# A change to a kernel

A Trainium2 kernel in raw Bass. Each change is traced through the code before it is run; then its result is given, and at the end why.

## The inputs

From the reference program:

~~~python
kernel_name = 'mk_perceiver_d2_seqx_r4_be23e5'
~~~

The reference program's inputs, by name, type and shape:

~~~text
x: float32 [32, 32, 256]
ctx_1024: float32 [32, 257, 256]
L0_xattn_w_q: float32 [256, 256]
L0_xattn_w_k: float32 [256, 256]
L0_xattn_w_v: float32 [256, 256]
L0_xattn_w_o: float32 [256, 256]
L0_xattn_b_o: float32 [256]
L0_attn_norm_w: float32 [256]
L0_attn_W_in: float32 [1024, 256]
L0_attn_conv_w: float32 [512, 1, 4]
L0_attn_conv_b: float32 [512]
L0_attn_W_x: float32 [192, 512]
L0_attn_W_dt: float32 [512, 64]
L0_attn_b_dt: float32 [512]
L0_attn_A_log: float32 [512, 64]
L0_attn_Dp: float32 [512]
L0_attn_W_out: float32 [256, 512]
L0_ffn_g1: float32 [256]
L0_ffn_g2: float32 [256]
L0_ffn_Wq: float32 [256, 256]
L0_ffn_Wkc: float32 [64, 256]
L0_ffn_Wvc: float32 [64, 256]
L0_ffn_Wo: float32 [256, 256]
L0_ffn_Wr: float32 [8, 256]
L0_ffn_expert_bias: float32 [8]
L0_ffn_sW1: float32 [256, 256]
L0_ffn_sW2: float32 [256, 256]
L0_ffn_sW3: float32 [256, 256]
L0_ffn_eW1: float32 [8, 256, 256]
L0_ffn_eW2: float32 [8, 256, 256]
L0_ffn_eW3: float32 [8, 256, 256]
L1_attn_Wq: float32 [256, 256]
L1_attn_Wk: float32 [256, 256]
L1_attn_Wv: float32 [256, 256]
L1_attn_conv_q: float32 [256, 4]
L1_attn_conv_k: float32 [256, 4]
L1_attn_conv_v: float32 [256, 4]
L1_attn_W_init: float32 [1, 16, 16, 16]
L1_attn_ln_gamma: float32 [16]
L1_attn_ln_beta: float32 [16]
L1_attn_Wg: float32 [256, 256]
L1_attn_Wo: float32 [256, 256]
L1_ffn_gate_w: float32 [256, 8]
L1_ffn_gate_b: float32 [8]
L1_ffn_w1: float32 [8, 256, 512]
L1_ffn_b1: float32 [8, 512]
L1_ffn_w2: float32 [8, 512, 256]
L1_ffn_b2: float32 [8, 256]
~~~

## The kernel

This version passes the check below. Parts that the changes do not touch are left out, as marked.

~~~python
from contextlib import ExitStack
import concourse.bass as bass
import numpy as np
from concourse import mybir
ALU = mybir.AluOpType
ACT = mybir.ActivationFunctionType
AX = mybir.AxisListType
F32 = mybir.dt.float32
BF16 = mybir.dt.bfloat16
U32 = mybir.dt.uint32
P = 128
B = 32
L = 32
T = B * L
D = 256
DC = D // P
HALF = 512
NH = T // HALF
TT = T // P
SK = 257
XH = 16
DK = D // XH
# ... lines 23 to 29 left out
BIG = 1e30
# ... lines 31 to 50 left out
class Sems:
    def __init__(self, nc, ctx, first):
        self.nc, self.ctx, self.made, self.base = nc, ctx, {}, {}
        self.count = {}
        for stage, n, means in NORMS:
            if stage >= first:
                for kind, events in (("in", 1), ("mean", means), ("xc", means), ("sq", NH), ("var", NH), ("sd", NH), ("rec", NH), ("bc", NH),
                                     ("out", NH if means else NH * DC)):
                    self.add(f"{n}_{kind}", f"norm_{kind}", events)
        for stage, n, groups, a, d in DENSE:
            if stage >= first:
                for kind, events in (("mm", groups), ("ev_a", a), ("ev_d", d)):
                    self.add(f"{n}_{kind}", f"dense_{kind}", events)
        for stage, shared, n, events in SHARED:
            if stage >= first:
                self.add(n, shared, events)
    def add(self, name, shared, events):
# ... lines 68 to 75 left out
    def at(self, name, n):
        return self[name], self.base.get(name, (name, 0))[1] + n
class Chain:
    def __init__(self, eng, sem):
        self.eng, self.sem, self.n = eng, sem, 0
    def link(self, ins):
        self.n += 1
        ins.then_inc(self.sem, 1)
        self.eng.wait_ge(self.sem, self.n)
    def step(self, ins):
        self.n += 1
        ins.then_inc(self.sem, 1)
    def sync(self):
        self.eng.wait_ge(self.sem, self.n)
def build(nc, A, out, first=0, last=5):
    ctx = ExitStack()
    with ctx:
        S = Sems(nc, ctx, first)
        ar = ctx.enter_context(nc.sbuf_tensor("arena", [P, 51 * 1024], F32))
        ps = ctx.enter_context(nc.psum_tensor("ps", [P, 8, HALF], F32))
        dist = nc.dram_tensor("dist", (3, T, 87), F32, kind="Internal").ap()
        def view(off, *shape):
            n = int(np.prod(shape))
            v = ar[:, off:off + n]
            if len(shape) == 1:
                return v
            names = "abcd"[:len(shape)]
            return v.rearrange(f"p ({' '.join(names)}) -> p {' '.join(names)}", **dict(zip(names, shape)))
        def bview(off, *shape):
            n = int(np.prod(shape))
            v = ar[:, off:off + (n + 1) // 2].bitcast(BF16)
            if len(shape) == 1:
                return v
            names = "abcd"[:len(shape)]
            return v.rearrange(f"p ({' '.join(names)}) -> p {' '.join(names)}", **dict(zip(names, shape)))
# ... lines 111 to 113 left out
        EXTRA = 46 * K + 64
# ... lines 115 to 119 left out
        identb = bview(CONST + 428, P)
# ... lines 121 to 125 left out
        def load(sp, name, *pairs, shared=None):
            if shared:
                S.add(name, shared, 16 * len(pairs))
# ... lines 129 to 133 left out
        def dense_pe(pe, name, groups, owners, banks):
            nb = len(banks)
            for g, (rows, pairs) in enumerate(groups):
# ... lines 137 to 139 left out
                for k, (lhsT, rhs) in enumerate(pairs):
# ... lines 141 to 166 left out
        def norm_act(act, name, src, sq, eps_n, rms=False):
# ... lines 168 to 174 left out
            for h in range(NH):
                act.wait_ge(*S.at(f"{name}_var", h + 1))
                nc.scalar.activation(n_sd[:, 4 * h:4 * h + 4], ps[:, h, 4 * h:4 * h + 4], ACT.Sqrt,
                                     bias=eps[:, eps_n:eps_n + 1]).then_inc(S[f"{name}_sd"], 1)
        def norm_dve(ch, name, src, xc, dst, rms=False, gain=None):
            dve = ch.eng
            if not rms:
                for h in range(NH):
                    dve.wait_ge(*S.at(f"{name}_mean", h + 1))
                    sl = slice(h * HALF, (h + 1) * HALF)
                    nc.vector.tensor_tensor(xc[:, :, sl], src[:, :, sl],
                                            ps[:, h:h + 1, :].broadcast_to([P, DC, HALF]),
                                            ALU.subtract).then_inc(S[f"{name}_xc"], 1)
# ... lines 188 to 191 left out
            for h in range(NH):
                dve.wait_ge(*S.at(f"{name}_bc", h + 1))
                sl = slice(h * HALF, (h + 1) * HALF)
# ... lines 195 to 204 left out
        x0 = dict(
            wq=view(20 * K, DC, D), wk=view(20 * K + 512, DC, D), wv=view(21 * K, DC, D), wo=view(21 * K + 512, DC, D),
            bo=view(22 * K, DC),
            slope=bview(22 * K + 16, 4, P), pos=bview(22 * K + 16 + 256, SK + 1),
# ... lines 209 to 214 left out
            plast=view(12 * K, 4, B), pick=view(12 * K + 128, 2, P), own=view(12 * K + 384, L),
# ... lines 216 to 227 left out
        def x_loads(sp):
            load(sp, "ld_x", (x0["wq"], A["L0_xattn_w_q"]), (x0["wk"], A["L0_xattn_w_k"]),
                 (x0["wv"], A["L0_xattn_w_v"]), (x0["wo"], A["L0_xattn_w_o"]), (x0["bo"], A["L0_xattn_b_o"]), (x0["cl"], A["ctx_lastT"]),
                 *((x0["slope32"][r:r + 6], A["c_slope"]) for r in (0, 64)), *((x0["pos32"][r:r + 6], A["c_pos"]) for r in (0, 64)),
                 (x0["pick"], A["c_pick"]), (x0["own"], A["c_own"]), shared="loads")
# ... lines 233 to 240 left out
        def x_pe(pe):
# ... lines 242 to 269 left out
            def scores(b, j):
# ... lines 271 to 274 left out
                for c in range(DC):
                    for k in range(2):
                        g, r = 2 * c + k, slice(64 * k, 64 * k + 64)
                        nc.tensor.matmul(ps[:, g, 0:SK], x0["qb"][j][r, g * P:(g + 1) * P], x0["kT"][j][r, c, :],
                                         start=True, stop=False)
                    for k in range(2):
                        g, r = 2 * c + k, slice(64 * k, 64 * k + 6)
# ... lines 282 to 329 left out
        def x_act(act):
            act.wait_ge(*S.at("ld_const", dma_n["ld_const"]))
            norm_act(act, "xn", Xn, Xo, 0)
            def keys(b, j):
                act.wait_ge(*S.at("x_k", b + 1))
                nc.scalar.copy(x0["kT"][j], ps[:, 4:6, 0:SK]).then_inc(S["x_kev"], 1)
            def exps(b, j):
                act.wait_ge(*S.at("x_max", b + 1))
                for g in range(4):
                    nc.scalar.activation(x0["p"][j][:, g, :], ps[:, g, 0:SK], ACT.Exp,
                                         bias=x0["st"][j][:, 0, g:g + 1],
                                         accum_out=x0["st"][j][:, 1, g:g + 1]).then_inc(S["x_exp"], 1)
            def turned(b):
                act.wait_ge(*S.at("x_pt", 2 * b + 1))
                act.wait_ge(*S.at("x_or", b + 1))
                nc.scalar.copy(x0["pT"][:, 0, :], ps[:, 4, :]).then_inc(S["x_pt0ev"], 1)
            keys(0, 0)
            exps(0, 0)
            with act.Fori(0, B // 2 - 1) as i:
                b = 2 * i
                keys(b + 1, 1)
                turned(b)
                exps(b + 1, 1)
                keys(b + 2, 0)
                turned(b + 1)
                exps(b + 2, 0)
            keys(B - 1, 1)
            turned(B - 2)
            exps(B - 1, 1)
            turned(B - 1)
        def x_dve(ch):
# ... lines 361 to 370 left out
            ch.link(nc.vector.tensor_reduce(x0["par"], hmask.rearrange("p (a i) -> p i a", i=2), AX.X, ALU.add))
            nc.vector.tensor_copy(x0["vl"].rearrange("p c b -> p (c b)"), ps[:, 0, 0:DC * B]).then_inc(S["x_vlast"], 1)
            for r in (slice(0, 6), slice(64, 70)):
# ... lines 374 to 387 left out
            def outs(b):
# ... lines 389 to 395 left out
                nc.vector.scalar_tensor_tensor(out=Xo[:, :, bass.ds(b * L, L)], in0=two[:, :, 0, :], scalar=x0["par"][:, 0:1],
                                               in1=om, op0=ALU.mult, op1=ALU.add).then_inc(S["x_or"], 1)
# ... lines 398 to 416 left out
            for g in range(4):
                nc.vector.tensor_tensor(x0["spread"][:, g], x0["plast"][:, g, :].unsqueeze(2).broadcast_to([P, B, L]),
                                        x0["own"].unsqueeze(1).broadcast_to([P, B, L]), ALU.mult).then_inc(S["x_spread"], 1)
            outs(B - 1)
            dve.wait_ge(*S.at("x_vlast", 1))
            for g in range(4):
                c, h = g // 2, g % 2
                dve.wait_ge(*S.at("x_last", g + 1))
                ch.link(nc.vector.tensor_tensor(
# ... lines 426 to 428 left out
                nc.vector.tensor_tensor(half(Xo, c, h), half(Xo, c, h), half(x0["last"], c, h),
                                        ALU.add).then_inc(S["x_whole"], 1)
            for g in range(4):
                m, h = g // 2, g % 2
                dve.wait_ge(*S.at("xw_mm", g + 1))
                ch.link(nc.vector.scalar_tensor_tensor(out=half(xT, m, h), in0=ps[:, g, :], scalar=x0["bo"][:, m:m + 1],
                                                       in1=half(xT, m, h), op0=ALU.add, op1=ALU.add))
# ... lines 436 to 479 left out
        m_diag = view(EXTRA, IC, KW, P)
# ... lines 481 to 484 left out
        TAIL = EXTRA + 2048
# ... lines 486 to 506 left out
        def m_load(sp):
# ... lines 508 to 513 left out
            with nc.allow_non_contiguous_dma(reason="the bias as one row"):
# ... lines 515 to 580 left out
        def m_pe(pe):
# ... lines 582 to 587 left out
            def product(bank, rows, pairs, done):
                for k, (lhsT, rhs) in enumerate(pairs):
# ... lines 590 to 647 left out
            def spread(n, weights, g, t, u):
# ... lines 649 to 651 left out
                for jj in range(2):
                    r = slice(32 * (2 * u + jj), 32 * (2 * u + jj) + 32)
# ... lines 654 to 704 left out
        def m_act(act):
            act.wait_ge(*S.at("ld_m0", dma_n["ld_m0"]))
            for c in range(IC):
                for j in range(KW):
                    nc.scalar.activation(m_diag[:, c, j, :], ident, ACT.Copy,
                                         scale=m_cw[:, c, j:j + 1]).then_inc(S["m_taps"], 1)
# ... lines 711 to 716 left out
            for h in range(NH):
                for c in range(IC):
                    g = IC * h + c
                    act.wait_ge(*S.at("mc_mm", g + 1))
                    nc.scalar.activation(half(m_u, c, h), ps[:, g, :], ACT.Silu,
                                         bias=m_cb1[:, c:c + 1]).then_inc(S["mc_ev_a"], 1)
                act.wait_ge(*S.at("m_dtmm", h + 1))
                nc.scalar.copy(m_dt[0:64, h * HALF:(h + 1) * HALF], ps[0:64, IC * h, :]).then_inc(S["m_dtev"], 1)
                act.wait_ge(*S.at("m_cmm", h + 1))
                per = PAIRS // NH
                for s in range(SEQS):
                    r = slice(NS * s, NS * s + NS)
                    nc.scalar.copy(m_C[r, h * per * L * SEQS:(h + 1) * per * L * SEQS]
# ... lines 730 to 732 left out
                nc.scalar.copy(m_Btok[:, 4 * h:4 * h + 4].rearrange("p q n -> p (q n)"),
# ... lines 734 to 740 left out
                nc.scalar.activation(m_e[:, 4 * h:4 * h + 4], m_e[:, 4 * h:4 * h + 4], ACT.Exp, scale=-1.0).then_inc(S["m_e"], 1)
# ... lines 742 to 746 left out
            nc.scalar.copy(m_EA, ps[:, 3, :]).then_inc(S["m_eaev"], 1)
            def decay(g, t, u):
                act.wait_ge(*S.at("m_use", fill_x(g, t, u) + 1))
                nc.scalar.activation(m_xa[:, u, t % 2], m_xa[:, u, t % 2], ACT.Exp, scale=-1.0).then_inc(S["m_dec"], 1)
            def keep(n):
                v = n // YB
                act.wait_ge(*S.at("m_y", n + 1))
                if v >= 2 and n % YB == 0:
                    act.wait_ge(*S.at(f"m_yk{v % 2}", 32 * (v // 2)))
                nc.scalar.copy(m_ys[:, v % 2, n % YB, :], ps[:, 6 + n % 2, :]).then_inc(S["m_yev"], 1)
            for g in range(GROUPS):
                for t in range(L):
# ... lines 759 to 761 left out
                    if L * g + t >= 2:
                        keep(L * g + t - 2)
            for n in range(L * GROUPS - 2, L * GROUPS):
                keep(n)
        LOG1P = (1.0, -0.49999982118, 0.33332559466, -0.24987269938, 0.19890744985, -0.16105680168,
                 0.12418411672, -0.08244141191, 0.04147793353, -0.01340739243, 0.00203021383)
        def m_dve(ch):
# ... lines 769 to 778 left out
            ch.link(nc.vector.tensor_reduce(two, ident.rearrange("p (j r) -> p r j", r=32)[:, 0:SEQS, :], AX.X, ALU.add))
            nc.vector.tensor_copy(m_sel, two.unsqueeze(2).broadcast_to([P, SEQS, NS])).then_inc(S["m_selok"], 1)
            for h in range(NH):
                e, p = (v[:, 4 * h:4 * h + 4] for v in (m_e, m_p))
                dve.wait_ge(*S.at("m_e", h + 1))
                ch.link(nc.vector.tensor_scalar(p, e, LOG1P[-1], None, ALU.mult))
                for k in range(len(LOG1P) - 2, 0, -1):
                    ch.link(nc.vector.scalar_tensor_tensor(out=p, in0=p, scalar=LOG1P[k], in1=e,
                                                           op0=ALU.add, op1=ALU.mult))
                nc.vector.scalar_tensor_tensor(out=p, in0=p, scalar=LOG1P[0], in1=e,
                                               op0=ALU.add, op1=ALU.mult).then_inc(S["m_log"], 1)
# ... lines 790 to 801 left out
            def state(g, t, u):
# ... lines 803 to 810 left out
                nc.vector.tensor_tensor(m_h[:, u, t % 2], m_xa[:, u, t % 2], ps[:, ring(n):ring(n) + 2, :],
                                        ALU.add).then_inc(S["m_use"], 1)
# ... lines 813 to 819 left out
            for h in range(NH):
                for c in range(IC):
                    dve.wait_ge(*S.at("m_yT", IC * h + c + 1))
                    nc.vector.scalar_tensor_tensor(out=half(m_yg, c, h), in0=half(m_u, c, h),
                                                   scalar=m_dp[:, c:c + 1], in1=ps[:, 4 * h + c, :],
                                                   op0=ALU.mult, op1=ALU.add).then_inc(S["my_ev"], 1)
            dve.wait_ge(*S.at("m_res", 1))
            for g in range(4):
                m, h = g % 2, g // 2
                dve.wait_ge(*S.at("mo_mm", g + 1))
                ch.link(nc.vector.tensor_tensor(half(xT, m, h), half(xT, m, h), ps[:, g, :], ALU.add))
        def m_pool(pool):
# ... lines 832 to 834 left out
            nc.gpsimd.tensor_tensor(xT, xT, U[1], ALU.add).then_inc(S["m_res"], 1)
# ... lines 836 to 839 left out
            for h in range(NH):
                pool.wait_ge(*S.at("m_log", h + 1))
                pool.wait_ge(*S.at("md_ev", 8 * h + 8))
                for q in range(4 * h, 4 * h + 4):
                    nc.gpsimd.tensor_tensor(m_delta[:, q, :], m_delta[:, q, :], m_p[:, q, :],
                                            ALU.add).then_inc(S["m_delta"], 1)
# ... lines 846 to 861 left out
        def router_areas(o):
            return dict(w=view(o, DC, E), b=view(o + 16, E), lg=view(o + 24, TT, E), pr=view(o + 88, TT, E),
                        m8=view(o + 152, TT, E), ix=view(o + 216, TT, E).bitcast(U32), ixf=view(o + 280, TT, E),
                        e1=view(o + 344, TT, E), e2=view(o + 408, TT, E), s=view(o + 472, 4, TT),
                        cT=view(o + 512, T), cS=view(o + 512 + T, T), part=bview(o + 512 + 2 * T, 3, T))
# ... lines 867 to 882 left out
        def route_dve(ch, n, R, renorm):
            dve, ln = ch.eng, ch.link
# ... lines 885 to 888 left out
            ln(v.tensor_tensor(R["lg"], ps[:, 4, 0:TT * E].rearrange("p (t e) -> p t e", e=E),
                               R["b"].unsqueeze(1).broadcast_to([P, TT, E]), ALU.add))
            ln(v.tensor_reduce(R["s"][:, 0, :], R["lg"], AX.X, ALU.max))
            v.tensor_tensor(R["lg"], R["lg"], over_e(R["s"][:, 0, :]), ALU.subtract).then_inc(S[n + "_sub"], 1)
            dve.wait_ge(*S.at(n + "_exp", 1))
            ln(v.tensor_reduce(R["s"][:, 0, :], R["pr"], AX.X, ALU.add))
            ln(v.reciprocal(R["s"][:, 0, :], R["s"][:, 0, :]))
            ln(v.tensor_tensor(R["pr"], R["pr"], over_e(R["s"][:, 0, :]), ALU.mult))
            for t in range(TT):
                ch.step(v.max(R["m8"][:, t, :], R["pr"][:, t, :]))
            ch.sync()
            for t in range(TT):
                ch.step(v.max_index(R["ix"][:, t, :], R["m8"][:, t, :], R["pr"][:, t, :]))
# ... lines 902 to 904 left out
            if renorm:
                v.tensor_tensor(R["s"][:, 1, :], w2, w1, ALU.subtract).then_inc(S[n + "_d"], 1)
                dve.wait_ge(*S.at(n + "_e2", 1))
                ln(v.tensor_scalar(R["s"][:, 1, :], R["s"][:, 2, :], 1.0, None, ALU.add))
# ... lines 909 to 911 left out
            for k, (w, e) in enumerate(((w1, "e1"), (w2, "e2"))):
                ln(v.tensor_tensor(R[e], iota8.unsqueeze(1).broadcast_to([P, TT, E]), over_e(R["ixf"][:, :, k]),
                                   ALU.is_equal))
                ln(v.tensor_tensor(R[e], R[e], over_e(w), ALU.mult))
            v.tensor_tensor(R["e1"], R["e1"], R["e2"], ALU.add).then_inc(S[n + "_cm"], 1)
            dve.wait_ge(*S.at(n + "_cT", 1))
            ln(v.tensor_copy(R["cT"][0:E, :], ps[0:E, 5:7, :].rearrange("p a b -> p (a b)")))
        def route_parts(ch, n, R):
            rest, part = R["cT"], R["part"]
            ch.eng.wait_ge(*S.at(n + "_zero", 1))
            for k in range(3):
# ... lines 923 to 926 left out
                ch.link(ins)
                ch.link(nc.vector.tensor_tensor(R["cS"][0:E, :], rest[0:E, :], part[0:E, k, :], ALU.subtract))
# ... lines 929 to 953 left out
        def f_load(sp):
# ... lines 955 to 966 left out
            for g in range(TT):
                sp.dma_start(d_ctx[g], A["ctxT"][:, :, g * (SL * SK):(g + 1) * (SL * SK)]).then_inc(S[f"d_ctx{g % 2}"], 16)
# ... lines 969 to 974 left out
        def f_pe(pe):
# ... lines 976 to 990 left out
            def sc(t):
# ... lines 992 to 995 left out
                for hd in range(4):
                    r = slice(64 * (hd % 2), 64 * (hd % 2) + 64)
# ... lines 998 to 1027 left out
            def up(v, h, j, e):
# ... lines 1029 to 1050 left out
            up(0, 0, 1, None)
            up(1, 1, 1, None)
            down(0, 0, 1, True, False)
            def expert_pair(i, first_pair):
                for j in range(2):
                    v = 4 * i + 2 + 2 * j
                    pe.wait_ge(*S.at(f"fe_wt{j}", 32 * i + 32 + 32 * j))
                    up(v, 0, j, 2 * i + j)
                    down(v - 1, 1, 1 - j, first_pair and j == 0, False)
                    up(v + 1, 1, j, 2 * i + j)
# ... lines 1061 to 1065 left out
        def f_act(act):
# ... lines 1067 to 1069 left out
            for n in range(2):
                act.wait_ge(*S.at("f_v", n + 1))
                nc.scalar.copy(f_v[:, 4 * n:4 * n + 4, :].rearrange("p a b -> p (a b)"), ps[:, 6 + n, :])\
                    .then_inc(S["f_vev"], 1)
            for t in range(TT + 1):
                if t < TT:
                    act.wait_ge(*S.at("f_max", t + 1))
                    for hd in range(4):
                        nc.scalar.activation(f_S[t % 2][:, hd, :], f_S[t % 2][:, hd, :], ACT.Exp,
                                             bias=f_st[t % 2][:, 0, hd:hd + 1],
                                             accum_out=f_st[t % 2][:, 1, hd:hd + 1]).then_inc(S["f_exp"], 1)
                if t >= 1:
# ... lines 1082 to 1084 left out
                    nc.scalar.copy(f_pT[(t - 1) % 2], ps[:, 4 + (t - 1) % 2, :]).then_inc(S["f_ptev"], 1)
# ... lines 1086 to 1098 left out
        def f_dve(ch):
# ... lines 1100 to 1109 left out
            def soft(t):
# ... lines 1111 to 1114 left out
                nc.vector.tensor_tensor(f_S[t % 2].rearrange("p (o c) k -> p o c k", o=2),
                                        ps[:, 2 * (t % 2):2 * (t % 2) + 2, 0:2 * P].rearrange("p o (c k) -> p o c k", c=2),
                                        f_neg.unsqueeze(1).unsqueeze(1).broadcast_to([P, 2, 2, P]), ALU.add).then_inc(S["f_sm"], 1)
                dve.wait_ge(*S.at("f_sm", t + 1))
                ch.link(nc.vector.tensor_reduce(st[:, 2, :], f_S[t % 2], AX.X, ALU.max))
# ... lines 1120 to 1129 left out
            for g in range(4):
                m, h = g // 2, g % 2
                dve.wait_ge(*S.at("fw_mm", g + 1))
                ch.link(nc.vector.tensor_tensor(half(U[1], m, h), half(U[1], m, h),
                                                ps[:, (0, 1, 6, 7)[g], :], ALU.add))
# ... lines 1135 to 1138 left out
            def product(v, r, h, f, e):
# ... lines 1140 to 1145 left out
                if e:
                    dve.wait_ge(*S.at("fe_c", v - 1))
                    ins = nc.vector.tensor_tensor(f_h[h][:, f, :], f_sb, ps[:, 6 + h, :], ALU.mult)
# ... lines 1149 to 1161 left out
            for g in range(4):
                ch.link(nc.vector.tensor_tensor(half(xT, g // 2, g % 2), half(xT, g // 2, g % 2),
                                                ps[:, g, :], ALU.add))
        def heads_out(dve, t):
            dve.wait_ge(*S.at("f_pv", t + 1))
            for o in range(2):
                r = slice(64 * o, 64 * o + 64)
# ... lines 1169 to 1171 left out
        def f_pool(pool):
# ... lines 1173 to 1179 left out
            nc.gpsimd.tensor_tensor(xT, xT, U[1], ALU.add).then_inc(S["f_res"], 1)
        SEG = 3
        W = -(-SK // SEG)
        WW = W + 1
        SLOTS = L + SEG - 1
        PB = SEG * B
        SL = 4
        d_m2 = U[3]
        d_ctx = [view(28 * K + 2056 * g if g < TT - 1 else EXTRA, DC, SL * SK) for g in range(TT)]
        d_sq = [view(8 * K + 2056 * g, DC, SL * SK) for g in range(TT)]
        d_dt = [view(8 * K + 2056 * TT + 264 * g, SEG, WW) for g in range(TT)]
        d_bb = view(43280, TT)
        d_tm = [view(43296 + 256 * j, D) for j in range(2)]
        d_R = view(2 * K, SLOTS + 1, WW)
# ... lines 1194 to 1219 stand in the diff
                    sp.dma_start(d_ct[g][r], A["ctx_rows"][r, g * SL:g * SL + SL]).then_inc(S[f"d_rows{g // 4}"], 16)
        def d_pe(pe):
            norm_pe(pe, "dn", xT, U[2])
            def tile(g):
                if g < ACT_SQ:
                    pe.wait_ge(*S.at("d_sq", g + 1))
                else:
                    pe.wait_ge(*S.at("d_ss", g - ACT_SQ + 1))
                if g >= 4:
                    pe.wait_ge(*S.at("d_clip", 2 * g - 6))
                for k in range(DC):
                    for bi in range(SL):
                        own = slice(bi * SK, (bi + 1) * SK)
                        nc.tensor.matmul(ps[32 * bi:32 * bi + 32, g % 4, 0:SK],
                                         d_m2[:, k, g * P + 32 * bi:g * P + 32 * bi + 32],
                                         d_ctx[g][:, k, own], start=(k == 0), stop=False)
                for k in range(DC):
                    for bi in range(SL):
                        own = slice(bi * SK, (bi + 1) * SK)
                        mm = nc.tensor.matmul(ps[32 * bi:32 * bi + 32, g % 4, 0:SK], ones, d_sq[g][:, k, own],
# ... lines 1240 to 1242 left out
                pe.wait_ge(*S.at(f"d_ctx{j}", 16 * TT // 2))
            pe.wait_ge(*S.at("d_m2", 1))
            tile(0)
            pe.wait_ge(*S.at("d_tsq", 1))
            for g in range(TT):
                for k in range(DC):
                    mm = nc.tensor.matmul(ps[:, 4, g:g + 1], U[2][:, k, g * P:(g + 1) * P], ones[:, 0:1],
                                          start=(k == 0), stop=(k == 1))
            mm.then_inc(S["d_bb"], 1)
            for g in range(1, TT):
# ... lines 1253 to 1261 stand in the diff
                if g >= 2:
                    pe.wait_ge(*S.at("d_add", g - 1))
                for c in range(DC):
                    mm = nc.tensor.transpose(ps[:, 6 + g % 2, c * P:(c + 1) * P], d_tm[g % 2][:, c * P:(c + 1) * P], ident)
                mm.then_inc(S["d_tr"], 1)
            def expand(g):
                pe.wait_ge(*S.at(f"d_rows{g // 4}", 32 * 4))
                if g >= 2:
                    pe.wait_ge(*S.at("d_tm", g - 1))
                for k in range(SEG):
                    for bi in range(SL):
                        mm = nc.tensor.matmul(ps[32 * bi:32 * bi + 32, 4 + g % 2, 0:D],
# ... lines 1274 to 1280 stand in the diff
                turn(g - 1)
            turn(TT - 1)
        def d_act(act):
            def squares(g):
                nc.scalar.activation(d_sq[g], d_ctx[g], ACT.Square).then_inc(S["d_sq"], 1)
            def centred(h):
                act.wait_ge(*S.at("dn_xc", h + 1))
                nc.scalar.activation(U[2][:, :, h * HALF:(h + 1) * HALF], U[1][:, :, h * HALF:(h + 1) * HALF],
                                     ACT.Square).then_inc(S["dn_sq"], 1)
            def deviation(h):
                act.wait_ge(*S.at("dn_var", h + 1))
                nc.scalar.activation(n_sd[:, 4 * h:4 * h + 4], ps[:, h, 4 * h:4 * h + 4], ACT.Sqrt,
                                     bias=eps[:, 0:1]).then_inc(S["dn_sd"], 1)
            def root(g):
                act.wait_ge(*S.at("d_clip", 2 * g + 2))
                nc.scalar.activation(d_dt[g][:, 0, 2:WW], d_dt[g][:, 0, 2:WW], ACT.Sqrt).then_inc(S["d_sqrt"], 1)
                nc.scalar.activation(d_dt[g][:, 1:SEG, 1:WW], d_dt[g][:, 1:SEG, 1:WW], ACT.Sqrt).then_inc(S["d_sqrt"], 1)
# ... lines 1298 to 1302 left out
                centred(h)
            squares(1)
            for h in range(NH):
                deviation(h)
            squares(2)
            act.wait_ge(*S.at("dn_out", 2))
            nc.scalar.activation(U[2], U[1], ACT.Square).then_inc(S["d_tsq"], 1)
            squares(3)
            root(0)
# ... lines 1312 to 1326 stand in the diff
                    act.wait_ge(*S.at("d_tr", g - 1))
                nc.scalar.copy(d_tm[g % 2], ps[:, 4 + g % 2, 0:D]).then_inc(S["d_tm"], 1)
        def by_lane(n, k):
            return d_F[lane(k), n, 2:].rearrange("p (s m) -> p s m", m=WW)
        def by_slot(n):
            return d_F[0:PB, n, 2:].rearrange("p (s m) -> p s m", m=WW)
        def d_dve(ch):
            dve = ch.eng
            norm_dve(ch, "dn", xT, U[1], U[1])
            nc.vector.tensor_scalar(d_m2, U[1], -2.0, None, ALU.mult).then_inc(S["d_m2"], 1)
            for g in range(TT):
                ch.step(nc.vector.memset(d_dt[g][:, :, 0:1], 0.0))
            ch.sync()
            for g in range(TT):
                ch.step(nc.vector.memset(d_dt[g][:, 0, 1:2], BIG))
            dve.wait_ge(*S.at("d_bb", 1))
            ch.link(nc.vector.tensor_copy(d_bb, ps[:, 4, 0:TT]))
            for g in range(TT):
                dve.wait_ge(*S.at("d_ab", g + 1))
                own = d_bb[:, g:g + 1]
                nc.vector.tensor_scalar(d_dt[g][:, 0, 2:WW], ps[:, g % 4, 0:W - 1], own, 0.0, ALU.add,
                                        ALU.max).then_inc(S["d_clip"], 1)
                nc.vector.tensor_scalar(d_dt[g][:, 1:SEG, 1:WW],
                                        ps[:, g % 4, W - 1:SK].rearrange("p (k i) -> p k i", i=W), own, 0.0, ALU.add,
                                        ALU.max).then_inc(S["d_clip"], 1)
            R, least, D_ = d_R[0:PB], d_least[0:PB], d_D[0:PB]
            E_, VD, V_ = d_E[0:PB], d_VD[0:PB], d_V[0:PB]
            lf, dg, up = (by_slot(n) for n in range(3))
            ch.step(nc.vector.memset(R[:, 0, :], BIG))
            ch.step(nc.vector.memset(d_least[lane(0), :, 0:1], BIG))
            for k in range(SEG):
                if k:
                    ch.step(nc.vector.memset(d_D[lane(k), 0:k], BIG))
                if k < SEG - 1:
                    ch.step(nc.vector.memset(d_D[lane(k), k + L:SLOTS], BIG))
            ch.step(nc.vector.memset(d_F[0:PB, :, 0:2], 0.0))
            for v in (lf, dg, up):
                ch.step(nc.vector.memset(v[:, :, 0:1], 0.0))
            ch.step(nc.vector.memset(E_, 0.0))
# ... lines 1366 to 1419 stand in the diff
                nc.vector.tensor_tensor(dst, dst, ps[:, 6 + g % 2, 0:D].rearrange("p (c j) -> p c j", c=DC),
                                        ALU.add).then_inc(S["d_add"], 1)
            dve.wait_ge(*S.at("d_add", TT))
        def d_pool(pool):
            pool.wait_ge(*S.at("dn_in", 1))
            for j in range(2):
# ... lines 1426 to 1447 stand in the diff
        t_sq = [U[9], U[10]]
        t_v = view(22 * K, TT, D)
        t_o = view(24 * K, TT, D)
        t_osq = view(18 * K, TT, D)
        t_qm = [view(26 * K + 2048 * j, DC, HPC, P) for j in range(2)]
        t_S = [view(30 * K + 2048 * j, XH, P) for j in range(2)]
        t_w = [view(34 * K + 512 * n, DC, D) for n in range(5)]
        t_W0 = view(37 * K, DC, P)
        t_tril = view(37 * K + 256, P)
# ... lines 1457 to 1462 left out
        def t_load(sp):
            sp.wait_ge(*S.at("tn_in", 1))
            load(sp, "ld_t", *((t_w[n], A["L1_attn_W" + x]) for n, x in enumerate("qkvgo")), (t_cw, A["L1_attn_conv"]),
# ... lines 1466 to 1543 left out
        def t_act(act):
            norm_act(act, "tn", U[1], U[2], 0)
            for g in range(16):
# ... lines 1547 to 1549 left out
                nc.scalar.copy(half(dst, m, h), ps[:, g % 8, :]).then_inc(S["tp_ev_a"], 1)
# ... lines 1551 to 1560 left out
            nc.scalar.activation(t_ns[:, 0, :], ps[:, 4, 0:2 * P], ACT.Sqrt, bias=eps[:, 3:4]).then_inc(S["t_root"], 1)
            silu(4)
            silu(5)
            for n in range(4):
                act.wait_ge(*S.at("t_vT", n + 1))
                nc.scalar.copy(t_v[:, 2 * n:2 * n + 2, :].rearrange("p a b -> p (a b)"), ps[:, 4 + (n + 1) % 4, :])\
                    .then_inc(S["t_vev"], 1)
            def evict(t):
                act.wait_ge(*S.at("t_om", t + 1))
                nc.scalar.copy(t_o[:, t, :], ps[:, 4 + t % 2, 0:D]).then_inc(S["t_oev"], 1)
            def squares(h):
                act.wait_ge(*S.at("t_cen", h + 1))
                own = slice(TT // NH * h, TT // NH * (h + 1))
                nc.scalar.activation(t_osq[:, own, :], t_o[:, own, :], ACT.Square).then_inc(S["t_osq"], 1)
            def deviation(h):
                act.wait_ge(*S.at("t_var", h + 1))
                nc.scalar.activation(t_st[:, 1, h * TG:(h + 1) * TG], t_st[:, 0, h * TG:(h + 1) * TG], ACT.Sqrt,
                                     bias=eps[:, 0:1], scale=1.0 / DK).then_inc(S["t_sd"], 1)
# ... lines 1579 to 1586 left out
        def t_dve(ch):
            dve, ln = ch.eng, ch.link
# ... lines 1589 to 1591 left out
            for n in range(6):
# ... lines 1593 to 1596 left out
                ln(v.scalar_tensor_tensor(out=y, in0=x, scalar=t_cw[:, w, c, KW - 1:KW], in1=x,
                                          op0=ALU.mult, op1=ALU.add))
                for s in range(1, KW):
                    ins = v.scalar_tensor_tensor(out=y3[:, :, s:], in0=x3[:, :, :L - s],
                                                 scalar=t_cw[:, w, c, KW - 1 - s:KW - s], in1=y3[:, :, s:],
                                                 op0=ALU.mult, op1=ALU.add)
# ... lines 1603 to 1627 left out
            def centre(h):
                dve.wait_ge(*S.at("t_oev", TT // NH * (h + 1)))
                o4 = heads(t_o, h)
                ln(v.tensor_reduce(stat(0, h), o4, AX.X, ALU.add))
                ln(v.tensor_scalar(stat(1, h), stat(0, h), 1.0 / DK, None, ALU.mult))
                v.tensor_tensor(o4, o4, wide(stat(1, h)), ALU.subtract).then_inc(S["t_cen"], 1)
            def variance(h):
                dve.wait_ge(*S.at("t_osq", h + 1))
                v.tensor_reduce(stat(0, h), heads(t_osq, h), AX.X, ALU.add).then_inc(S["t_var"], 1)
            def scaled(h):
# ... lines 1638 to 1642 left out
                v.tensor_tensor(o4, o4, t_bet.unsqueeze(1).broadcast_to([P, TG, DK]), ALU.add).then_inc(S["t_ln"], 1)
# ... lines 1644 to 1659 left out
            for g in range(4):
                m, h = g % 2, g // 2
                dve.wait_ge(*S.at("to_mm", g + 1))
                ln(v.tensor_tensor(half(xT, m, h), half(xT, m, h), ps[:, 4 + g, :], ALU.add))
# ... lines 1664 to 1693 left out
        def g_pe(pe):
# ... lines 1695 to 1698 left out
            def up(v, h, j, e):
# ... lines 1700 to 1724 left out
            def expert_pair(i, first_pair):
                for j in range(2):
                    v = 4 * i + 2 * j
                    pe.wait_ge(*S.at(f"ge_wt{j}", 48 * i + 48))
                    up(v, 0, j, 2 * i + j)
                    if not (first_pair and j == 0):
                        down(v - 1, 1, 1 - j, False)
                    up(v + 1, 1, j, 2 * i + j)
# ... lines 1733 to 1737 left out
        def g_act(act):
            norm_act(act, "gn", U[1], U[2], 0)
            route_act(act, "gr", f_R, False)
            def relu(r, f, j):
# ... lines 1742 to 1744 left out
                nc.scalar.activation(g_sa[:, f % 2, :], ps[:, 4 + f % 2, :], ACT.Relu,
                                     bias=g_b1[j][:, f:f + 1]).then_inc(S["ge_sa"], 1)
# ... lines 1747 to 1754 left out
        def g_dve(ch):
# ... lines 1756 to 1774 left out
            for g in range(4):
                ch.link(nc.vector.tensor_tensor(half(xT, g // 2, g % 2), half(xT, g // 2, g % 2),
                                                ps[:, g, :], ALU.add))
# ... lines 1778 to 1787 left out
        def _(sp):
            x_load(sp)
            for s in range(first, last + 1):
# ... lines 1791 to 1795 left out
        def _(dve):
            ch = Chain(dve, S["dve_own"])
            dve.wait_ge(*S.at("ld_const", dma_n["ld_const"]))
            ch.link(nc.vector.tensor_copy(identb, ident))
            for s in range(first, last + 1):
# ... lines 1801 to 1804 left out
        def _(act):
            for s in range(first, last + 1):
                stages[s][2](act)
        @block.gpsimd
        def _(pool):
            for s in range(first, last + 1):
                stages[s][4](pool)
        @block.tensor
        def _(pe):
            for s in range(first, last + 1):
# ... lines 1815 to 1821 left out
def constants():
    def split(v):
        parts = []
        for _ in range(3):
# ... lines 1826 to 1849 left out
    c["c_neg"] = np.where(tok[:, None] == tok[None], 0.0, -BIG).astype(np.float32)
    c["c_tril"] = ((tok[:, None] == tok[None]) & (p[:, None] <= p[None])).astype(np.float32)
    return c
def layout(inputs):
# ... lines 1854 to 1885 left out
    back = np.concatenate([ctx[:, ::-1], np.zeros((B, 3 * rt - SK, D), np.float32)], axis=1)
    a["ctx_rows"] = np.ascontiguousarray(back.reshape(B, 3, rt, D).transpose(2, 0, 1, 3))
    pre = "L1_attn_"
    for x in "qkvgo":
        a[pre + "W" + x] = feat(inputs[pre + "W" + x])
# ... lines 1891 to 1919 left out
~~~

## The check

Each version is built for the chip and then run in the instruction-level simulator with its race detector on. The run must end, and the outputs must be finite and agree with the reference within bounds. A version can fail by a data race, a semaphore race, a deadlock, NaN or inf, wrong values, a read of memory that it has not written, or a refusal by the build. The simulator fills memory that was never written with NaN and refuses most reads of bytes that still belong to an earlier tile. The race detector takes semaphore waits and drains, with what follows from them, as order. Queue order serves between TensorE's matmuls and transposes, except in the row-tile case below; on another engine it does not order a compute instruction's write after an earlier compute instruction's read, whatever the distance. It also counts as data races, when nothing orders them, two engines on one PSUM bank and 32-partition quadrant, reads included; two matmuls from different row tiles of one tiling mode into one bank and quadrant; and two Pool instructions in which different Q7 cores both read or both write the same 16 partitions, the cores being counted from each operand's start partition. A wait on an engine's compute instruction covers its earlier compute instructions. Most reads of SBUF or PSUM bytes last written under another tensor's name are refused, padding included.

## Change 1, to the kernel above

~~~diff
--- before.py
+++ after.py
@@ -1194,26 +1194,34 @@
         d_E, d_VD = view(5093, WW), view(5093 + WW, 2, WW)
         d_F = bview(5376, 3, 2 + SLOTS * WW)
         d_V = bview(9816, SLOTS, WW)
-        d_stay = bview(11296, SLOTS, WW)
         d_least = view(12776, SLOTS, WW)
-        d_D = view(12776 + SLOTS * WW, SLOTS, WW)
+        d_D = view(EXTRA + 2056, SLOTS, WW)
         d_M = view(12776, SLOTS, PB)
         d_ct = [view(18696 + 3072 * g, SL, SEG, D) for g in range(TT)]
         ACT_SQ = 5
-        CHUNKS = ((0, 7), (7, 14), (14, 21), (21, 27), (27, SLOTS))
-        NC = len(CHUNKS) - 1
         TINY = 1e-30
-        TURNED = (25, 16, 7, 0)
+        PER = 3
+        LAST = (SLOTS - 1) // PER - 1
+        def turned_to(n):
+            e = min(n // PER, LAST)
+            return e, (SLOTS - 1 if e == LAST else PER * e + PER - 1) - n
         def lane(k):
             return slice(B * k, B * k + B)
         def d_load(sp):
-            for g in range(TT):
+            def keep(g):
                 sp.wait_ge(*S.at("d_sqrt", 2 * g + 2))
-                sp.dma_start(dist[:, g * P:(g + 1) * P].rearrange("k p i -> p k i"), d_dt[g]).then_inc(S["d_out0"], 16)
-            sp.wait_ge(*S.at("d_out0", 16 * TT))
-            for k in range(SEG):
-                sp.dma_start(d_D[lane(k), k:k + L].rearrange("p j i -> p (j i)"),
-                             dist[k].rearrange("(b j) i -> b (j i)", j=L)).then_inc(S["d_back"], 16)
+                sp.dma_start(dist[:, g * P:(g + 1) * P].rearrange("k p i -> p k i"), d_dt[g]).then_inc(S[f"d_out{g % 2}"], 16)
+            def back(g):
+                sp.wait_ge(*S.at(f"d_out{g % 2}", 16 * (g // 2) + 16))
+                for k in range(SEG):
+                    r = slice(B * k + SL * g, B * k + SL * g + SL)
+                    sp.dma_start(d_D[r, k:k + L].rearrange("p j i -> p (j i)"),
+                                 dist[k, g * P:(g + 1) * P].rearrange("(b j) i -> b (j i)", j=L)).then_inc(S["d_back"], 16)
+            keep(0)
+            for g in range(1, TT):
+                keep(g)
+                back(g - 1)
+            back(TT - 1)
             sp.wait_ge(*S.at("d_ab", TT))
             for g in range(TT):
                 for r in (slice(0, 80), slice(80, W)):
@@ -1253,9 +1261,11 @@
                 tile(g)
             for n in range(SLOTS):
                 s = SLOTS - 1 - n
-                t = n // 9
+                e, o = turned_to(n)
+                if e >= 4 and o == (3 if e == LAST else PER - 1):
+                    pe.wait_ge(*S.at("d_mev", e - 3))
                 pe.wait_ge(*S.at("d_v", n + 1))
-                nc.tensor.transpose(ps[0:W, t, :].bitcast(BF16)[:, (s - TURNED[t]) * PB:(s - TURNED[t] + 1) * PB],
+                nc.tensor.transpose(ps[0:W, e % 4, :].bitcast(BF16)[:, o * PB:o * PB + PB],
                                     d_V[0:PB, s, 1:WW], identb[0:PB, 0:PB]).then_inc(S["d_vT"], 1)
             def turn(g):
                 pe.wait_ge(*S.at("d_tm", g + 1))
@@ -1274,7 +1284,7 @@
                                               d_M[0:W, k:k + L, B * k + SL * g + bi], d_ct[g][0:W, bi, SEG - 1 - k, :],
                                               start=(k == 0), stop=(k == SEG - 1))
                 mm.then_inc(S["d_exp"], 1)
-            pe.wait_ge(*S.at("d_mev", len(TURNED)))
+            pe.wait_ge(*S.at("d_mev", SLOTS // PER))
             expand(0)
             for g in range(1, TT):
                 expand(g)
@@ -1312,15 +1322,22 @@
             squares(4)
             for g in range(1, TT):
                 root(g)
-            for n, (a, b) in enumerate(CHUNKS[:NC]):
-                act.wait_ge(*S.at("d_least", n + 1))
-                nc.scalar.activation(d_stay[0:PB, a:b, 1:WW], by_slot(2)[:, a:b, 1:WW], ACT.Copy,
-                                     bias=1.0, scale=-1.0).then_inc(S["d_sort"], 1)
-            for t, lo in enumerate(TURNED):
-                hi = TURNED[t - 1] if t else SLOTS
-                act.wait_ge(*S.at("d_vT", SLOTS - lo))
-                nc.scalar.copy(d_M[0:W, lo:hi].rearrange("p s b -> p (s b)"),
-                               ps[0:W, t, :].bitcast(BF16)[:, 0:(hi - lo) * PB]).then_inc(S["d_mev"], 1)
+            for s in range(SLOTS):
+                act.wait_ge(*S.at("d_fwd", max(3 * s, 1)))
+                nc.scalar.copy(d_least[lane(1), s, 0:1], d_R[lane(0), s, W:WW]).then_inc(S["d_least"], 1)
+            def turned(first, n):
+                lo, (e, _) = SLOTS - first - n, turned_to(first)
+                act.wait_ge(*S.at("d_vT", first + n))
+                nc.scalar.copy(d_M[0:W, lo:lo + n].rearrange("p s b -> p (s b)"),
+                               ps[0:W, e % 4, :].bitcast(BF16)[:, 0:n * PB])\
+                    .then_inc(S["d_mev"], 1)
+            for n in range(SLOTS - 1):
+                act.wait_ge(*S.at("d_v", n + 1))
+                for k in range(SEG - 1):
+                    nc.scalar.copy(d_E[lane(k), 0:1], d_V[lane(k + 1), SLOTS - 1 - n, W:WW]).then_inc(S["d_choice"], 1)
+                if n >= 4 and n % PER == 1:
+                    turned(n - 4, PER)
+            turned(SLOTS - 4, 4)
             for g in range(TT):
                 act.wait_ge(*S.at("d_exp", g + 1))
                 if g >= 2:
@@ -1366,54 +1383,43 @@
             ch.sync()
             ch.step(nc.vector.memset(d_E[lane(SEG - 1), 1:2], 1.0))
             ch.link(nc.vector.memset(d_R[lane(0), 0, 1:2], 0.0))
-            dve.wait_ge(*S.at("d_back", 16 * SEG))
-            def across(a, b):
-                ch.link(nc.vector.tensor_tensor(lf[:, a:b, W:0:-1], R[:, a:b, 0:W], R[:, a:b, 1:WW], ALU.is_gt))
-            def within(a, b):
-                return nc.vector.scalar_tensor_tensor(out=up[:, a:b, 1:WW], in0=lf[:, a:b, 1:WW], scalar=TINY,
-                                                      in1=least[:, a:b, W:0:-1], op0=ALU.mult, op1=ALU.is_gt)
-            def edges(a, b):
-                for k in range(SEG - 1):
-                    for v in (1, 2):
-                        ch.step(nc.vector.tensor_copy(by_lane(v, k)[:, a:b, 0:1], by_lane(v, k + 1)[:, a + 1:b + 1, W:WW]))
-                ch.sync()
-            for n, (a, b) in enumerate(CHUNKS):
-                for s in range(a, b):
-                    prev = R[:, s]
-                    nc.vector.tensor_tensor(least[:, s, 1:WW], prev[:, 1:WW], prev[:, 0:W], ALU.min).then_inc(S["d_fwd"], 1)
-                    for k in range(1, SEG):
-                        nc.vector.tensor_copy(d_least[lane(k), s, 0:1], d_R[lane(k - 1), s, W:WW]).then_inc(S["d_fwd"], 1)
-                    dve.wait_ge(*S.at("d_fwd", 4 * s + 3))
-                    nc.vector.tensor_tensor_scan(R[:, s + 1], least[:, s], D_[:, s], BIG,
-                                                 ALU.min, ALU.add).then_inc(S["d_fwd"], 1)
-                    dve.wait_ge(*S.at("d_fwd", 4 * s + 4))
-                across(a, b)
-                if n:
-                    dve.wait_ge(*S.at("d_xs", n))
-                    within(*CHUNKS[n - 1]).then_inc(S["d_least"], 1)
-            ch.link(nc.vector.tensor_tensor(least[:, a:b, 1:WW], R[:, a + 1:b + 1, 0:W], least[:, a:b, 1:WW], ALU.subtract))
-            ch.link(within(a, b))
-            ch.link(nc.vector.scalar_tensor_tensor(out=dg[:, a:b, 1:WW], in0=lf[:, a:b, 1:WW], scalar=0.0,
-                                                   in1=up[:, a:b, 1:WW], op0=ALU.is_equal, op1=ALU.is_gt))
-            ch.link(nc.vector.tensor_tensor(lf[:, a:b, 1:WW], lf[:, a:b, 1:WW], up[:, a:b, 1:WW], ALU.is_gt))
-            edges(a, b - 1)
+            dve.wait_ge(*S.at("d_back", 16 * SEG * TT))
+            for s in range(SLOTS):
+                prev = R[:, s]
+                nc.vector.tensor_tensor(least[:, s, 1:WW], prev[:, 1:WW], prev[:, 0:W], ALU.min).then_inc(S["d_fwd"], 1)
+                nc.vector.tensor_copy(d_least[lane(2), s, 0:1], d_R[lane(1), s, W:WW]).then_inc(S["d_fwd"], 1)
+                dve.wait_ge(*S.at("d_fwd", 3 * s + 2))
+                dve.wait_ge(*S.at("d_least", s + 1))
+                nc.vector.tensor_tensor_scan(R[:, s + 1], least[:, s], D_[:, s], BIG,
+                                             ALU.min, ALU.add).then_inc(S["d_fwd"], 1)
+                dve.wait_ge(*S.at("d_fwd", 3 * s + 3))
+            own = slice(1, WW)
+            ch.step(nc.vector.tensor_tensor(dg[:, :, W:0:-1], R[:, 0:SLOTS, 0:W], R[:, 0:SLOTS, own], ALU.is_le))
+            ch.link(nc.vector.tensor_tensor(least[:, :, own], R[:, 1:SLOTS + 1, 0:W], least[:, :, own], ALU.subtract))
+            ch.link(nc.vector.scalar_tensor_tensor(out=up[:, :, own], in0=dg[:, :, own], scalar=-TINY,
+                                                   in1=least[:, :, W:0:-1], op0=ALU.mult, op1=ALU.is_ge))
+            ch.step(nc.vector.scalar_tensor_tensor(out=lf[:, :, own], in0=dg[:, :, own], scalar=0.0,
+                                                   in1=up[:, :, own], op0=ALU.is_equal, op1=ALU.is_gt))
+            ch.sync()
+            ch.link(nc.vector.tensor_tensor(dg[:, :, own], dg[:, :, own], up[:, :, own], ALU.is_gt))
+            for k in range(SEG - 1):
+                for v in (1, 2):
+                    ch.step(nc.vector.tensor_copy(by_lane(v, k)[:, 0:SLOTS - 1, 0:1], by_lane(v, k + 1)[:, 1:SLOTS, W:WW]))
+            ch.sync()
             for n in range(SLOTS):
                 s = SLOTS - 1 - n
-                if s == a + 1:
-                    dve.wait_ge(*S.at("d_choice", NC))
-                    edges(0, a)
+                if n:
+                    dve.wait_ge(*S.at("d_choice", 2 * n))
                 nc.vector.tensor_tensor_scan(V_[:, s], d_F[0:PB, 2, 1 + s * WW:1 + s * WW + WW], E_, 0.0,
                                              ALU.mult, ALU.add).then_inc(S["d_v"], 1)
                 if n == SLOTS - 1:
                     break
                 dve.wait_ge(*S.at("d_v", n + 1))
-                for k in range(SEG - 1):
-                    nc.vector.tensor_copy(d_E[lane(k), 0:1], d_V[lane(k + 1), s, W:WW]).then_inc(S["d_bw"], 1)
                 nc.vector.tensor_tensor(VD, V_[:, s].unsqueeze(1).broadcast_to([PB, 2, WW]),
                                         d_F[0:PB, 0:2, 2 + s * WW:2 + s * WW + WW], ALU.mult).then_inc(S["d_bw"], 1)
-                dve.wait_ge(*S.at("d_bw", 4 * n + 3))
+                dve.wait_ge(*S.at("d_bw", 2 * n + 1))
                 nc.vector.tensor_tensor(E_[:, 1:WW], VD[:, 0, 1:WW], VD[:, 1, 0:W], ALU.add).then_inc(S["d_bw"], 1)
-                dve.wait_ge(*S.at("d_bw", 4 * n + 4))
+                dve.wait_ge(*S.at("d_bw", 2 * n + 2))
             for g in range(TT):
                 dve.wait_ge(*S.at("d_tr", g + 1))
                 dst = xT[:, :, g * P:(g + 1) * P]
@@ -1426,22 +1432,6 @@
                 pool.wait_ge(*S.at(f"d_ctx{j}", 16 * TT // 2))
             for g in range(ACT_SQ, TT):
                 nc.gpsimd.tensor_tensor(d_sq[g], d_ctx[g], d_ctx[g], ALU.mult).then_inc(S["d_ss"], 1)
-            R, least = d_R[0:PB], d_least[0:PB]
-            lf, dg, up = (by_slot(n) for n in range(3))
-            def leaving(n):
-                a, b = CHUNKS[n]
-                stay = d_stay[0:PB, a:b, 1:WW]
-                pool.wait_ge(*S.at("d_sort", n + 1))
-                nc.gpsimd.tensor_tensor(lf[:, a:b, 1:WW], lf[:, a:b, 1:WW], stay, ALU.mult).then_inc(S["d_ms"], 1)
-                pool.wait_ge(*S.at("d_ms", n + 1))
-                nc.gpsimd.tensor_tensor(dg[:, a:b, 1:WW], stay, lf[:, a:b, 1:WW], ALU.subtract).then_inc(S["d_choice"], 1)
-            for n, (a, b) in enumerate(CHUNKS[:NC]):
-                pool.wait_ge(*S.at("d_fwd", 4 * b))
-                nc.gpsimd.tensor_tensor(least[:, a:b, 1:WW], R[:, a + 1:b + 1, 0:W], least[:, a:b, 1:WW],
-                                        ALU.subtract).then_inc(S["d_xs"], 1)
-                if n:
-                    leaving(n - 1)
-            leaving(NC - 1)
         t_raw = [U[2], U[3], U[4]]
         t_g = U[5]
         t_x = [U[6], U[7], U[8]]
~~~

### Trace

1. Hunks in order.
- H1: removes `d_stay`, `CHUNKS`, `TURNED`; moves `d_D` to `EXTRA + 2056`; adds `PER = 3`, `LAST`, `turned_to`. `d_load` becomes `keep(g)` (semaphores `d_out0`/`d_out1`) interleaved with `back(g)` (4-partition DMAs into `d_D`, `d_back`).
- H2: transposes go to bank `e % 4`, offset `o * PB`, with a new wait on `d_mev`.
- H3: `expand` waits for `d_mev >= SLOTS // PER`.
- H4: ScalarE copies the lane-1 edge of `d_least` (wait `d_fwd`, increment `d_least`) and the `d_E` edges (wait `d_v`, increment `d_choice`), and evacuates PSUM in `turned`.
- H5: VectorE forward loop with 3 increments per slot, choice masks computed whole, backward loop with 2 increments per slot.
- H6: Pool loses `leaving` and the subtraction, with their waits on `d_sort`, `d_ms`, `d_fwd`.

2. Constants. W = 86, WW = 87, SLOTS = 34, PB = 96, LAST = 33 // 3 − 1 = 10. `d_D` holds 34 × 87 = 2958 words. K is left out; the `20 * K + 512`, `21 * K` spacing fits K = 1024. Then EXTRA = 47168, and `d_D` spans words 49224 to 52182 of 52224, bytes 196896 to 208728 of 208896. It fits. `d_ctx[7]` at EXTRA is 2 × 1028 = 2056 words and ends at 49224, so there is no overlap. `d_ct[7]` ends at 18696 + 8 × 3072 = 43272, below `d_bb`. The extent of `TAIL = EXTRA + 2048` from the earlier stage is left out.

3. Is every byte of `d_D` written? `back(g)` writes partitions 32k + 4g to 32k + 4g + 3, slots k to k + 31; over g = 0..7 these fill lane k. The memsets cover `0:k` and `k + L:SLOTS`. The source `dist[k, g*P:(g+1)*P]` rearranges to [4, 32 × 87], matching the destination. VectorE waits for `16 * SEG * TT` = 384, the total of 24 DMAs, so that wait is met only when all have landed.

4. `d_out` waits. SP issues, in order:
- keep(0): `d_out0` += 16.
- keep(1): `d_out1` += 16.
- back(0): wait `d_out0 >= 16`. Only keep(0) has been issued on `d_out0`.
- keep(2): `d_out0`, issued after that wait.
- back(1): wait `d_out1 >= 16`. Only keep(1) has been issued on `d_out1`.
- keep(3): `d_out1`; back(2): wait `d_out0 >= 32`, with keep(0) and keep(2) issued.
- keep(7), back(6): wait `d_out0 >= 64`; back(7): wait `d_out1 >= 64`.

Could a later DMA fill the count? The Trainium skill, DMA: Bandwidth & Descriptors, warns that two in-flight DMAs on one semaphore can meet a wait before the earlier one has landed. Here keep(g+2) is issued only after back(g)'s wait has passed, so each semaphore has one DMA in flight. Whether `d_out1` is declared is in left-out lines.

5. Forward loop. Slot s increments `d_fwd` to 3s+1 (min), 3s+2 (lane-2 copy) and 3s+3 (scan into `R[:, s+1]`).
- ScalarE at s ≥ 1 waits for 3s, the scan that wrote `R[:, s]`.
- At s = 0 it waits for 1. That min follows the `ch.link` on the `d_R` memset and the `ch.sync` on `R[:, 0, :]`, so both writes are covered.
- The scan waits for `d_least >= s + 1` and `d_fwd >= 3s + 2`. ScalarE's copy s needs only scan s−1, so no cycle forms.
- ScalarE writes column 0 of lane 1, VectorE's min writes columns 1 to 86; these are disjoint.
- `d_least` (words 12776 onward) overlays `d_sq`, read by TensorE; those reads precede `d_ab`, `d_clip`, `d_sqrt`, `d_out` and `d_back`, which precede the first `d_fwd`.
- Both ScalarE operands are 32 partitions starting at 0 and 32, quadrant starts.

6. Masks. The old code has lf0 = (R[i−1] > R[i]) and up = (lf0·TINY > x), with x = new_left − least. So with lf0 = 0, up means x < 0; with lf0 = 1, up means x ≤ 0. The new code has dg0 = is_le = 1 − lf0 and up = (−TINY·dg0 ≥ x). With dg0 = 1, up means x < 0 in effect; with dg0 = 0, up means x ≤ 0. These agree.
- New lf = (dg0 == 0) > up = lf0 and not up, as before.
- New dg = dg0 > up = (not lf0) and not up, as before.
- The `ch.step` on dg0 is covered by the next `ch.link`, whose wait counts both instructions. The lf read of dg precedes the dg overwrite through `ch.sync()`.
- Edge copies cover slots 0 to 32 from 1 to 33, as `edges(27, 33)` and `edges(0, 27)` did. Slot 33 column 0 keeps the zero memset.

7. Backward loop. ScalarE at n waits for `d_v >= n + 1`, then writes `d_E[lane(k), 0:1]` twice, reaching `d_choice` = 2n + 2.
- Scan n+1 waits for `2 * (n+1)`, which matches; the last trip n = 33 waits for 66 = 33 × 2.
- Does the write race scan n's read of `E_`? The `d_v` wait covers it.
- The other VectorE work in that window writes `E_[:, 1:WW]` and reads `V_`, `VD`, so it does not touch column 0.
- `d_bw` reaches 2n+1 and 2n+2, matching both waits.
- The copy turns bf16 into fp32 in SBUF, 32 partitions from 32 or 64 to 0 or 32.

8. Transposes. For n = 0, 1, 2: e = 0, o = 2, 1, 0, slots 33, 32, 31. `turned(0, 3)` has lo = 31, so slot 31 sits at offset 0, as o gives. For n = 30..33: e = 10, o = 3..0, bank 2; 4 × 96 = 384 bf16 fits a bank. `turned(30, 4)` has lo = 0, and n = 33 (slot 0) has o = 0.
`turned` runs at n = 4, 7, …, 31, giving first = 0, 3, …, 27, ten groups, plus the final one: 11 = 34 // 3, matching H3.

9. Bank reuse. Group e waits for `d_mev >= e − 3`, the evacuation of group e − 4 in the same bank. The condition fires at o = 2 for e = 4..9 and o = 3 for e = 10, the first transpose of each group.
- While ScalarE reads bank e % 4, the `d_mev` wait keeps TensorE within groups e+1 to e+3 at most, other banks. The Trainium skill, PSUM — Partial Sum Buffer, requires separation by bank and quadrant, and this wait gives it.
- ScalarE waits for `d_vT >= first + n`, so the whole group is written before it reads.
- The earlier VectorE reads of banks 0–3 (`d_clip`) precede `d_v` through the `d_back` wait.

10. Deadlock? `turned(n − 4)` at ScalarE trip n needs `d_vT >= n − 1`, which needs `d_v >= n − 1` (already met) and `d_mev >= e − 3`, from ScalarE's earlier calls. For e = 4, called at n = 16, `d_mev` is already 4. No cycle appears.

11. `d_M` gets written during the backward loop. It spans words 12776 to 16040, over `d_least`. VectorE's last read of `least` is the linked `up` instruction, before the first `d_v`. `d_V` ends at 9816 + 1479 = 11295, `d_F` at 5376 + 4440 = 9816, and `d_D` has left this range. ScalarE's own writes to `d_least` precede scans that precede `d_vT`. Nothing live lies under `d_M`.

12. Semaphore tables. The diff does not touch the left-out lines 31 to 50 and 68 to 75. `d_back` grows from 48 to 384, `d_choice` from 4 to 66, `d_least` from 4 to 34, `d_mev` from 4 to 11, and `d_out1` is new. How `add` and `S[...]` treat these names is left out.

13. Weighing. The printed lines show no unordered access, no ambiguous wait, no cycle and unchanged mask values. The riskiest new access is `back(g)` reading `dist` under alternating `d_out` semaphores, closed by `sp.wait_ge(*S.at(f"d_out{g % 2}", 16 * (g // 2) + 16))` standing before keep(g+2). The remaining doubt lies in the unseen semaphore bookkeeping. The forecast is a pass.

Verdict before the run: it passes the check (chance of passing: 77 in 100).

### Result

The version passed the check. It also gave the right result on a Trainium2 chip.

## Why change 1 passed

A near version failed with a data race:

~~~text
PsumBankConflict: PSUM bank conflict (core 0): Activation READ(ps) and the earlier PE WRITE(ps) both use PSUM bank 0, partitions 0-31, and nothing orders them: the earlier instruction is PE instruction #3760 and engine Activation is only synchronized with PE instructions through #3759.
Prior Instruction I-9829 :  PE Matmult wait:S[d_v]>=4 out=[dt.bfloat16@ps_set+480:[[8192, 86], [1, 96]]] in=[dt.bfloat16@arena_set+90968:[[104448, 96], [1, 96]], dt.bfloat16@arena_set+22243:[[104448, 96], [1, 86]]] start_tensor_calc=True stop_tensor_calc=True is_transpose=True tile_size=(128, 128) tile_position=(0, 0)  update:S[d_vT]++1
[cut]
~~~

From that version to this one:

~~~diff
--- before.py
+++ after.py
@@ -1200,7 +1200,10 @@
         d_ct = [view(18696 + 3072 * g, SL, SEG, D) for g in range(TT)]
         ACT_SQ = 5
+        TINY = 1e-30
         PER = 3
-        TINY = 1e-30
-        TURNED = (25, 16, 7, 0)
+        LAST = (SLOTS - 1) // PER - 1
+        def turned_to(n):
+            e = min(n // PER, LAST)
+            return e, (SLOTS - 1 if e == LAST else PER * e + PER - 1) - n
         def lane(k):
             return slice(B * k, B * k + B)
@@ -1259,7 +1262,9 @@
             for n in range(SLOTS):
                 s = SLOTS - 1 - n
-                t = n // 9
+                e, o = turned_to(n)
+                if e >= 4 and o == (3 if e == LAST else PER - 1):
+                    pe.wait_ge(*S.at("d_mev", e - 3))
                 pe.wait_ge(*S.at("d_v", n + 1))
-                nc.tensor.transpose(ps[0:W, t, :].bitcast(BF16)[:, (s - TURNED[t]) * PB:(s - TURNED[t] + 1) * PB],
+                nc.tensor.transpose(ps[0:W, e % 4, :].bitcast(BF16)[:, o * PB:o * PB + PB],
                                     d_V[0:PB, s, 1:WW], identb[0:PB, 0:PB]).then_inc(S["d_vT"], 1)
             def turn(g):
@@ -1322,8 +1327,8 @@
                 nc.scalar.copy(d_least[lane(1), s, 0:1], d_R[lane(0), s, W:WW]).then_inc(S["d_least"], 1)
             def turned(first, n):
-                lo, t = SLOTS - first - n, first // 9
+                lo, (e, _) = SLOTS - first - n, turned_to(first)
                 act.wait_ge(*S.at("d_vT", first + n))
                 nc.scalar.copy(d_M[0:W, lo:lo + n].rearrange("p s b -> p (s b)"),
-                               ps[0:W, t, :].bitcast(BF16)[:, (lo - TURNED[t]) * PB:(lo + n - TURNED[t]) * PB])\
+                               ps[0:W, e % 4, :].bitcast(BF16)[:, 0:n * PB])\
                     .then_inc(S["d_mev"], 1)
             for n in range(SLOTS - 1):
~~~

The weakest place is ScalarE's `turned`, which now evacuates PSUM after every three transposes (four in the last group) while TensorE goes on with later ones; the original also overlapped the two, but only a whole bank of transposes at a time. The rule is in the Trainium skill, PSUM — Partial Sum Buffer: two engines on one bank and quadrant collide even at disjoint columns. The message applies the same rule.

The near version kept `t = n // 9`, nine transposes per bank, but read after three. Its message names the transpose waiting `d_v>=4`, at offset 480: n = 3, s = 30, (30 − 25) × 96. The reader is likely `turned(0, 3)`, which waits for `d_vT >= 3` and reads bank 0 at columns 576 to 863, beside the write at 480 to 575. That collision on a chip: not run.

The original kernel was protected by `act.wait_ge(*S.at("d_vT", SLOTS - lo))`, which is 9 for bank 0, every transpose of that bank.

Here `ps[0:W, e % 4, :]` gives each group another bank than the three groups before it, so n = 3 lands in bank 1. `act.wait_ge(*S.at("d_vT", first + n))` covers the whole group. `pe.wait_ge(*S.at("d_mev", e - 3))` holds the first transpose of groups 4 to 10 until group e − 4 is evacuated.

The trace in hindsight. The forecast was right. Steps 8 and 9 decided it: offsets match `lo`, the bank rotates with `e % 4`, and reuse waits for `d_mev >= e - 3`. Step 13 ranked `back(g)` as riskiest, while the near version failed at the PSUM bank closed in step 9. There the rotation, not the `d_mev` wait, removes the reported conflict.

Step 2 rested on an inferred K = 1024 and the unseen extent of `TAIL`; steps 4 and 12 rested on left-out semaphore bookkeeping. The passing check settles that `d_D` fits and that the new counts and `d_out1` are accepted; the chip run gave the right result.

To carry over. When a PSUM evacuation is moved earlier to overlap the TensorE writes that feed it, check by bank and quadrant, not by column: the reader must wait for every write of the bank and quadrants it reads, later writes must go to another bank or quadrant, and reuse of the same bank and quadrant must wait for its evacuation.
